# A change to a kernel

A Trainium2 kernel in raw Bass. Each change is traced through the code before it is run; then its result is given, and at the end why.

## The inputs

From the reference program:

~~~python
kernel_name = 'mk_adaln_d1_jaxref_r2_1c199f'
~~~

The reference program's inputs, by name, type and shape:

~~~text
L0_attn_x: float32 [1, 8192, 512]
L0_attn_Wq: float32 [1024, 512]
L0_attn_Wk: float32 [1024, 512]
L0_attn_Wv: float32 [1024, 512]
L0_attn_Wo: float32 [512, 1024]
L0_attn_Wg: float32 [1024, 512]
L0_attn_Wog: float32 [1024, 512]
L0_attn_Wd: float32 [16, 512]
L0_attn_bd: float32 [16]
L0_attn_norm_w: float32 [1024]
L0_ffn_W_r: float32 [512, 512]
L0_ffn_W_k: float32 [512, 512]
L0_ffn_W_v: float32 [512, 512]
L0_ffn_mu_r: float32 [512]
L0_ffn_mu_k: float32 [512]
L0_c: float32 [1, 512]
L0_wmod: float32 [512, 3072]
~~~

## The kernel

This version passes the check below. Parts that the changes do not touch are left out, as marked.

~~~python
from contextlib import ExitStack
import concourse.bass as bass
from concourse import mybir
F32 = mybir.dt.float32
F32R = mybir.dt.float32r
BF16 = mybir.dt.bfloat16
ALU = mybir.AluOpType
ACT = mybir.ActivationFunctionType
P = 128
DM = 512
HID = 1024
H = 16
DH = HID // H
TOK = 8192
CH = 128
NC = 2
T = NC * CH
NT = TOK // T
KD = DM // P
NP = HID // P
LN_EPS = 1e-5
RMS_EPS = 1.1920928955078125e-07
SA, CA, GA, SB, CB, GB = range(6)
def hold(eng, sem, value):
    if isinstance(value, int) and value <= 0:
        return
    eng.wait_ge(sem, value)
def signals(nc, ctx, prefix, names):
    return {n: ctx.enter_context(nc.semaphore(f"{prefix}_{n}")) for n in names.split()}
def three_passes(nc, out, w_hi, w_lo, x_hi, x_lo, first, last):
    nc.tensor.matmul(out, w_hi, x_hi, start=first, stop=False)
    nc.tensor.matmul(out, w_hi, x_lo, start=False, stop=False)
    return nc.tensor.matmul(out, w_lo, x_hi, start=False, stop=last)
def norm_parts(nc, ctx, name, sets):
    n = {"s": signals(nc, ctx, name, "x stats mv var_eps rstd xn")}
    for part, shape in (("x", [P, NC, DM]), ("stats", [P, sets, NC, 6]), ("mv", [P, sets, NC, 2]),
                        ("var_eps", [P, sets, NC]), ("rstd", [P, sets, NC])):
        n[part] = ctx.enter_context(nc.sbuf_tensor(f"{name}_norm_{part}", shape, F32))
    return n
def prepare(nc, t, jobs, name, norm, x_first, first=None):
    NS, NB = 4, 4
    is_mod = [len(job) == 2 for job in jobs]
    scales = [not m and job[1] is not None for m, job in zip(is_mod, jobs)]
    before = lambda flags, n: sum(flags[:n])
    banks_before = lambda n: 4 * (n - before(is_mod, n))
    with ExitStack() as ctx:
        stage = [ctx.enter_context(nc.sbuf_tensor(f"{name}_stage{n}", [P, 4, 512], F32)) for n in range(NS)]
        scaled = ctx.enter_context(nc.sbuf_tensor(f"{name}_scaled", [P, 4, 512], F32))
        sign = ctx.enter_context(nc.sbuf_tensor(f"{name}_sign", [P, 4, KD], F32))
        sums = ctx.enter_context(nc.sbuf_tensor(f"{name}_sums", [P, 2, 512], F32))
        bank = [ctx.enter_context(nc.psum_tensor(f"{name}_ps{n}", [P, 512], F32)) for n in range(NB)]
        mod_ps = [ctx.enter_context(nc.psum_tensor(f"{name}_mod{n}", [P, 512], F32)) for n in range(2)]
        s = signals(nc, ctx, name, "turned hi lo scaled read sum mod_out gate step "
                    "small filled masks exp one silu wd wd_hi mu")
        loaded = [ctx.enter_context(nc.semaphore(f"{name}_loaded{n}")) for n in range(NS)]
        if first:
            NV = 2 * KD + NP
            wd_rows = ctx.enter_context(nc.sbuf_tensor("wd_rows", [H, DM], F32))
            vec_rows = ctx.enter_context(nc.sbuf_tensor("vec_rows", [NV, P], F32))
            c_col = ctx.enter_context(nc.sbuf_tensor("c_col", [P, KD], F32))
            silu = ctx.enter_context(nc.sbuf_tensor("silu", [P, 3, KD], F32))
            wd_ps = ctx.enter_context(nc.psum_tensor("wd_ps", [P, 512], F32))
        block = ctx.enter_context(nc.Block())
        @block.sync
        def _(sp):
            for n, job in enumerate(jobs):
                if n >= NS:
                    m = n - NS
                    if scales[m]:
                        sp.wait_ge(s["scaled"], before(scales, m + 1))
                    else:
                        sp.wait_ge(s["read"], m + 1)
                sp.dma_start(stage[n % NS][:, :, :], job[0]).then_inc(loaded[n % NS], 16)
                if n == 1:
                    sp.dma_start(norm["x"][:, :, :], x_first).then_inc(norm["s"]["x"], 16)
                if n == 0 and first:
                    sp.dma_start(c_col[:, :], first["c"].rearrange("a (p t) -> (a p) t", t=KD)).then_inc(s["small"], 16)
                    sp.dma_start(wd_rows[:, :], first["wd"]).then_inc(s["small"], 16)
                    for vec, r0, rows in (("mu_r", 0, KD), ("mu_k", KD, KD), ("norm_w", 2 * KD, NP)):
                        sp.dma_start(vec_rows[r0:r0 + rows, :],
                                     first[vec].rearrange("(t p) -> t p", p=P)).then_inc(s["small"], 16)
                    sp.dma_start(t["bd"][:, :], first["bd"].rearrange("(h a) -> h a", a=1)).then_inc(s["small"], 16)
        @block.tensor
        def _(pe):
            if first:
                pe.wait_ge(s["masks"], 1)
            for n, job in enumerate(jobs):
                if is_mod[n]:
                    m = before(is_mod, n)
                    pe.wait_ge(s["sum"], KD * (m + 1))
                    hold(pe, s["mod_out"], m - 1)
                    for b in range(KD):
                        last = nc.tensor.matmul(mod_ps[m % 2][:, b:b + 1], sums[:, m % 2, b * P:(b + 1) * P],
                                                t["ones"][:, 0:1], start=True, stop=True)
                    last.then_inc(s["read"], 1)
                    continue
                if scales[n]:
                    pe.wait_ge(s["scaled"], before(scales, n + 1))
                else:
                    pe.wait_ge(loaded[n % NS], 16 * (n // NS + 1))
                src = scaled if scales[n] else stage[n % NS]
                for k in range(4):
                    m = banks_before(n) + k
                    hold(pe, s["lo"], m - NB + 1)
                    for r in range(4):
                        last = nc.tensor.transpose(bank[m % NB][:, r * P:(r + 1) * P], src[:, r, k * P:(k + 1) * P],
                                                   t["ident"][:, :])
                    if k < 3:
                        last.then_inc(s["turned"], 1)
                last.then_inc(s["read"], 1)
                if n == 1 and first:
                    pe.wait_ge(s["small"], 16 * 6)
                    for k in range(KD):
                        nc.tensor.transpose(wd_ps[:, k * H:(k + 1) * H], wd_rows[:, k * P:(k + 1) * P],
                                            t["ident"][0:H, 0:H])
                    nc.tensor.transpose(wd_ps[:, KD * H:KD * H + NV], vec_rows[:, :],
                                        t["ident"][0:NV, 0:NV]).then_inc(s["wd"], 1)
        def bank_ready(eng, n, k):
            if k < 3:
                eng.wait_ge(s["turned"], 3 * (n - before(is_mod, n)) + k + 1)
            else:
                eng.wait_ge(s["read"], n + 1)
        @block.gpsimd
        def _(pool):
            if first:
                pool.wait_ge(s["filled"], 1)
                one = t["ones"][:, :]
                nc.gpsimd.affine_select(out=t["ident"][:, :], in_=one, compare_op=ALU.is_equal, fill=0.0, base=0,
                                        pattern=[[-1, P]], channel_multiplier=1)
                nc.gpsimd.affine_select(out=t["upto"][:, :], in_=one, compare_op=ALU.is_ge, fill=0.0, base=0,
                                        pattern=[[1, P]], channel_multiplier=-1)
                nc.gpsimd.affine_select(out=t["after"][:, :], in_=one, compare_op=ALU.is_gt, fill=0.0, base=0,
                                        pattern=[[-1, P]], channel_multiplier=1).then_inc(s["masks"], 1)
            pool.wait_ge(norm["s"]["var_eps"], 1)
            nc.gpsimd.tensor_tensor(norm["rstd"][:, 0, :], norm["var_eps"][:, 0, :], t["minus_half"][:, 0:NC],
                                    ALU.pow).then_inc(norm["s"]["rstd"], 1)
            for n, job in enumerate(jobs):
                if scales[n]:
                    if before(scales, n) == 0:
                        pool.wait_ge(s["gate"], sum(1 for m, q in zip(is_mod, jobs) if m and q[1] in (GA, GB)))
                    pool.wait_ge(loaded[n % NS], 16 * (n // NS + 1))
                    earlier = [m for m in range(n) if scales[m]]
                    if earlier:
                        pool.wait_ge(s["read"], earlier[-1] + 1)
                    for r in range(4):
                        last = nc.gpsimd.tensor_scalar(scaled[:, r, :], stage[n % NS][:, r, :], job[1][:, r:r + 1],
                                                       1.0, ALU.mult, ALU.mult)
                    last.then_inc(s["scaled"], 1)
        @block.scalar
        def _(act):
            if first:
                nc.scalar.preload_act_table_set("natural_log_exp_and_others")
                act.wait_ge(s["small"], 16 * 6)
                nc.scalar.activation(silu[:, 0, :], c_col[:, :], ACT.Exp, scale=-1.0).then_inc(s["exp"], 1)
            for n, job in enumerate(jobs):
                if is_mod[n]:
                    continue
                for k, (hi, _, col_scale) in enumerate(job[2]):
                    m = banks_before(n) + k
                    bank_ready(act, n, k)
                    if col_scale is None:
                        nc.scalar.copy(hi, bank[m % NB][:, :]).then_inc(s["hi"], 1)
                    else:
                        nc.scalar.activation(hi, bank[m % NB][:, :], ACT.Copy, scale=col_scale).then_inc(s["hi"], 1)
        @block.vector
        def _(dve):
            if first:
                nc.vector.memset(t["ones"][:, :], 1.0).then_inc(s["filled"], 1)
                nc.vector.memset(t["minus_half"][:, :], -0.5)
                nc.vector.memset(t["zeros"][:, :], 0.0)
                dve.wait_ge(s["exp"], 1)
                nc.vector.tensor_scalar(silu[:, 1, :], silu[:, 0, :], 1.0, None, ALU.add).then_inc(s["one"], 1)
                dve.wait_ge(s["one"], 1)
                nc.vector.reciprocal(silu[:, 2, :], silu[:, 1, :]).then_inc(s["one"], 1)
                dve.wait_ge(s["one"], 2)
                nc.vector.tensor_tensor(t["silu_c"][:, :], c_col[:, :], silu[:, 2, :], ALU.mult).then_inc(s["silu"], 1)
                dve.wait_ge(s["masks"], 1)
                nc.vector.tensor_copy(t["after_r"][:, :], t["after"][:, :])
            def finish_mod(n):
                v, m = jobs[n][1], before(is_mod, n)
                gates = sum(1 for mod, job in zip(is_mod[:n], jobs) if mod and job[1] in (GA, GB))
                dve.wait_ge(s["read"], n + 1)
                nc.vector.tensor_copy(t["mod"][:, v, :], mod_ps[m % 2][:, 0:KD]).then_inc(s["mod_out"], 1)
                dve.wait_ge(s["mod_out"], m + 1)
                g = t["mod"][:, v, :]
                if v in (CA, CB):
                    nc.vector.tensor_scalar(t["ca1" if v == CA else "cb1"][:, :], g, 1.0, None, ALU.add)
                if v in (GA, GB):
                    nc.vector.tensor_scalar(sign[:, 0, :], g, 0.0, 2.0, ALU.is_ge, ALU.mult)
                    nc.vector.scalar_tensor_tensor(out=sign[:, 1, :], in0=g, scalar=-1.0, in1=g, op0=ALU.mult,
                                                   op1=ALU.max).then_inc(s["step"], 1)
                    dve.wait_ge(s["step"], 2 * gates + 1)
                    nc.vector.tensor_scalar(sign[:, 2, :], sign[:, 1, :], 0.25, None, ALU.max)
                    nc.vector.tensor_scalar(sign[:, 3, :], sign[:, 0, :], -1.0, None, ALU.add).then_inc(s["step"], 1)
                    dve.wait_ge(s["step"], 2 * gates + 2)
                    nc.vector.tensor_tensor(t["ga" if v == GA else "gb"][:, :], sign[:, 2, :], sign[:, 3, :],
                                            ALU.mult).then_inc(s["gate"], 1)
                    dve.wait_ge(s["gate"], gates + 1)
            unfinished = None
            for n, job in enumerate(jobs):
                if n == 2:
                    dve.wait_ge(norm["s"]["x"], 16)
                    for c in range(NC):
                        last = nc.vector.bn_stats(norm["stats"][:, 0, c, :], norm["x"][:, c, :])
                    last.then_inc(norm["s"]["stats"], 1)
                    dve.wait_ge(norm["s"]["stats"], 1)
# ... lines 207 to 209 left out
                    dve.wait_ge(norm["s"]["mv"], 1)
                    nc.vector.tensor_scalar(norm["var_eps"][:, 0, :], norm["mv"][:, 0, :, 1], LN_EPS, None,
                                            ALU.add).then_inc(norm["s"]["var_eps"], 1)
                if n == 4:
# ... lines 214 to 218 left out
                if is_mod[n]:
                    m = before(is_mod, n)
                    dve.wait_ge(loaded[n % NS], 16 * (n // NS + 1))
                    for k in range(KD):
                        rows, weight = stage[n % NS][:, k, :], t["silu_c"][:, k:k + 1]
                        if k == 0:
                            if first:
                                dve.wait_ge(s["silu"], 1)
                            nc.vector.tensor_scalar(sums[:, m % 2, :], rows, weight, None, ALU.mult).then_inc(s["sum"], 1)
                        else:
                            dve.wait_ge(s["sum"], KD * m + k)
                            nc.vector.scalar_tensor_tensor(out=sums[:, m % 2, :], in0=rows, scalar=weight, in1=sums[:, m % 2, :],
                                                           op0=ALU.mult, op1=ALU.add).then_inc(s["sum"], 1)
                    if unfinished is not None:
                        finish_mod(unfinished)
                    unfinished = n
                    continue
                if unfinished is not None:
                    finish_mod(unfinished)
                    unfinished = None
                for k, (hi, lo, col_scale) in enumerate(job[2]):
                    m = banks_before(n) + k
                    dve.wait_ge(s["hi"], m + 1)
                    if col_scale is None:
                        nc.vector.tensor_tensor(lo, bank[m % NB][:, :], hi.bitcast(F32),
                                                ALU.subtract).then_inc(s["lo"], 1)
# ... lines 245 to 260 left out
KINDS = "gqk"
USES = [(kind, b) for b in range(4) for kind in KINDS] + [("v", 0), ("v", 1)]
USES += [(kind, b) for b in range(4, NP) for kind in KINDS] + [("v", 2), ("v", 3)]
BY_ACT = [u for u in USES if u[0] != "k"]
NU, NA = len(USES), len(BY_ACT)
def attention_pass(nc, t, W, norm, x_v, o_v):
    with ExitStack() as ctx:
        def sb(name, shape, dt=F32):
            return ctx.enter_context(nc.sbuf_tensor(name, shape, dt))
        def ps(name, shape):
            return ctx.enter_context(nc.psum_tensor(name, shape, F32))
# ... lines 272 to 312 left out
        store = [ctx.enter_context(nc.semaphore(f"a_store{n}")) for n in range(2)]
        block = ctx.enter_context(nc.Block())
        def evacuated(eng, i, u):
            if u < 0:
                i, u = i - 1, u + NU
                if isinstance(i, int) and i < 0:
                    return
            kind, b = USES[u]
            if kind == "k":
                hold(eng, s["k"], NP * i + b + 1)
            else:
                hold(eng, s["by_act"], NA * i + BY_ACT.index(USES[u]) + 1)
        def proj_done(i, use):
            return NU * i + USES.index(use) + 1
        def act_done(i, use):
            return NA * i + BY_ACT.index(use) + 1
        def sp_tile(sp, i, gla, proj, prep):
            j = i - 1
            if prep:
                hold(sp, s["xT"], KD * (i + 1))
                sp.dma_start(x[:, :, :], x_v[i + 1]).then_inc(s["x"], 16)
            if gla:
                for p in range(NP):
                    sp.wait_ge(s["o"], NP * j + p + 1)
                    sp.dma_start(o_v[j, :, :, p * P:(p + 1) * P], o[:, p % 2, :, :]).then_inc(store[p % 2], 16)
        @block.sync
        def _(sp):
            sp_tile(sp, 0, False, True, True)
            sp_tile(sp, 1, True, True, True)
            with sp.Fori(2, NT - 1) as i:
                sp_tile(sp, i, True, True, True)
            sp_tile(sp, NT - 1, True, True, False)
            sp_tile(sp, NT, True, False, False)
            for n in range(2):
                sp.wait_ge(store[n], 16 * NP // 2 * NT)
# ... lines 348 to 363 left out
        def turn_x(pe, n):
            pe.wait_ge(s["xn"], NC * (n + 1))
            hold(pe, s["hT"], KD * n)
            hold(pe, s["w_new"], n)
            for k in range(KD):
                for c in range(NC):
                    last = nc.tensor.transpose(psT[:, k, c * CH:(c + 1) * CH], x[:, c, k * P:(k + 1) * P],
                                               t["ident"][:, :])
                last.then_inc(s["xT"], 1)
        def pe_tile(pe, i, gla, proj, prep):
            j = i - 1
            for p in range(NP):
                n = NP * j + p
                if gla:
# ... lines 378 to 385 left out
                    for c in range(NC):
                        cols = slice(c * CH, (c + 1) * CH)
                        last = three_passes(nc, psS[:, 2 * c:2 * c + 2, :], k_hi[:, cols], k_lo[:, cols],
                                            q_hi[:, c, :, :], q_lo[:, c, :, :], True, True)
                    last.then_inc(s["score"], 1)
# ... lines 391 to 449 left out
        def _(pe):
            turn_x(pe, 0)
            pe_tile(pe, 0, False, True, True)
            pe_tile(pe, 1, True, True, True)
            with pe.Fori(2, NT - 1) as i:
                pe_tile(pe, i, True, True, True)
            pe_tile(pe, NT - 1, True, True, False)
            pe_tile(pe, NT, True, False, False)
        def affine_h(act, n):
            hold(act, s["h_lo"], KD * n)
            for k in range(KD):
                act.wait_ge(s["xT"], KD * n + 2 * (k // 2) + 2)
                nc.scalar.activation(hT[:, k, :], psT[:, k, :], ACT.Identity, bias=t["mod"][:, SA, k:k + 1],
                                     scale=t["ca1"][:, k:k + 1]).then_inc(s["hT"], 1)
        def round_h(act, i):
            act.wait_ge(s["hT"], KD * (i + 1))
            hold(act, s["proj"], NU * i)
            for k in range(KD):
                nc.scalar.copy(h_hi[:, k, :], hT[:, k, :]).then_inc(s["h_hi"], 1)
        def copy_v(act, i, b):
            c, half = b % 2, b // 2
            act.wait_ge(s["proj"], proj_done(i, ("v", b)))
            hold(act, s["gla"], NP * (i - 1) + 4 * (half + 1))
            nc.scalar.copy(v[:, c, half * 512:(half + 1) * 512],
                           psJ[USES.index(("v", b)) % 2][:, :]).then_inc(s["by_act"], 1)
        def copy_qg(act, i, b):
            act.wait_ge(s["proj"], proj_done(i, ("g", b)))
            hold(act, s["gate2"], NP * i + b)
            nc.scalar.activation(gate[:, 0, :], psJ[USES.index(("g", b)) % 2][:, 0:T], ACT.Exp,
                                 scale=-1.0).then_inc(s["by_act"], 1)
            act.wait_ge(s["proj"], proj_done(i, ("q", b)))
            hold(act, s["gla"], NP * (i - 1) + b + 1)
            nc.scalar.copy(q[:, b, :], psJ[USES.index(("q", b)) % 2][:, 0:T]).then_inc(s["by_act"], 1)
        def round_pair(act, i, p):
            n = NP * i + p
            hold(act, s["k"], n + 1)
            act.wait_ge(s["by_act"], act_done(i, ("q", p)))
            hold(act, s["score"], n)
            nc.scalar.copy(k_hi[:, :], kg[:, p, :])
            for h in range(2):
                r = slice(h * DH, (h + 1) * DH)
                last = nc.scalar.copy(q_hi[r, :, h, :], q[r, p, :].rearrange("p (c t) -> p c t", c=NC))
            last.then_inc(s["kq_hi"], 1)
# ... lines 493 to 532 left out
        def _(act):
            affine_h(act, 0)
            act.wait_ge(s["zero"], 1)
            act_tile(act, 0, False, True, True)
            act_tile(act, 1, True, True, True)
            with act.Fori(2, NT - 1) as i:
                act_tile(act, i, True, True, True)
            act_tile(act, NT - 1, True, True, False)
            act_tile(act, NT, True, False, False)
        def norm_stats(dve, n):
            dve.wait_ge(s["x"], 16 * (n + 1))
            for c in range(NC):
                last = nc.vector.bn_stats(stats[:, c, :], x[:, c, :])
            last.then_inc(s["stats"], 1)
            dve.wait_ge(s["stats"], n + 1)
            nc.vector.memset(tick[:, 0:1], 0.0)
            for c in range(NC):
                last = nc.vector.bn_aggr(mv[:, c, :], stats[:, c, :])
            last.then_inc(s["mv"], 1)
            dve.wait_ge(s["mv"], n + 1)
            nc.vector.tensor_scalar(var_eps[:, :], mv[:, :, 1], LN_EPS, None, ALU.add).then_inc(s["var_eps"], 1)
        def norm_x(dve, n):
            dve.wait_ge(s["rstd"], n + 1)
            for c in range(NC):
                nc.vector.tensor_scalar(x[:, c, :], x[:, c, :], mv[:, c, 0:1], rstd[:, c:c + 1], ALU.subtract,
                                        ALU.mult).then_inc(s["xn"], 1)
        def rest_h(dve, i, k):
            dve.wait_ge(s["h_hi"], KD * i + k + 1)
            nc.vector.tensor_tensor(h_lo[:, k, :], hT[:, k, :], h_hi[:, k, :].bitcast(F32),
                                    ALU.subtract).then_inc(s["h_lo"], 1)
        def gate_start(dve, i, b):
            dve.wait_ge(s["by_act"], act_done(i, ("g", b)))
            nc.vector.tensor_scalar(gate[:, 1, :], gate[:, 0, :], 1.0, None, ALU.add).then_inc(s["gate1"], 1)
            dve.wait_ge(s["gate1"], NP * i + b + 1)
            nc.vector.reciprocal(gate[:, 2, :], gate[:, 1, :]).then_inc(s["gate2"], 1)
        def gate_end(dve, i, b):
            dve.wait_ge(s["gate2"], NP * i + b + 1)
            dve.wait_ge(s["proj"], proj_done(i, ("k", b)))
            hold(dve, s["gla"], NP * (i - 1) + b + 1)
            nc.vector.tensor_tensor(kg[:, b, :], psJ[USES.index(("k", b)) % 2][:, 0:T], gate[:, 2, :],
                                    ALU.mult).then_inc(s["k"], 1)
        def rest_q(dve, i, p):
            dve.wait_ge(s["kq_hi"], NP * i + p + 1)
            for h in range(2):
                r = slice(h * DH, (h + 1) * DH)
                last = nc.vector.tensor_tensor(q_lo[r, :, h, :], q[r, p, :].rearrange("p (c t) -> p c t", c=NC),
                                               q_hi[r, :, h, :].bitcast(F32), ALU.subtract)
            last.then_inc(s["q_lo"], 1)
        def dve_tile(dve, i, gla, proj, prep):
            j = i - 1
            for p in range(NP):
# ... lines 584 to 624 left out
                if p == 2 and proj:
                    dve.wait_ge(s["z"], i + 1)
                    nc.vector.tensor_scalar(zt[:, 0, :], psZ, t["bd"][:, 0:1], None, ALU.add).then_inc(s["zb"], 1)
                    dve.wait_ge(s["zb"], i + 1)
                    nc.vector.scalar_tensor_tensor(out=zt[:, 1, :], in0=zt[:, 0, :], scalar=-1.0, in1=zt[:, 0, :],
                                                   op0=ALU.mult, op1=ALU.min).then_inc(s["softin"], 1)
                if p == 3 and proj:
# ... lines 632 to 634 left out
                    dve.wait_ge(s["soft"], i + 1)
                    nc.vector.tensor_scalar(zt[:, 4, :], zt[:, 1, :], -1.0, None, ALU.mult).then_inc(s["gT"], 1)
                if p == 5 and proj:
                    dve.wait_ge(s["g_turned"], i + 1)
# ... lines 639 to 675 left out
        def _(dve):
            nc.vector.memset(state[:, :, :], 0.0)
            nc.vector.memset(mid[:, :], 0.0)
            nc.vector.memset(q_lo[:, :, :, :].bitcast(F32), 0.0)
            nc.vector.memset(q_hi[:, :, :, :].bitcast(F32), 0.0).then_inc(s["zero"], 1)
            dve.wait_ge(s["zero"], 1)
            dve_tile(dve, 0, False, True, True)
            dve_tile(dve, 1, True, True, True)
            with dve.Fori(2, NT - 1) as i:
                dve_tile(dve, i, True, True, True)
            dve_tile(dve, NT - 1, True, True, False)
            dve_tile(dve, NT, True, False, False)
        def rsqrt(pool, n):
            pool.wait_ge(s["var_eps"], n + 1)
            nc.gpsimd.tensor_tensor(rstd[:, :], var_eps[:, :], t["minus_half"][:, 0:NC], ALU.pow).then_inc(s["rstd"], 1)
        def spread_g(pool, i, p):
            if p == 0:
                pool.wait_ge(s["g"], i + 1)
            hold(pool, s["a"], NP * i + p)
            for dst, g in ((r_hi, g_hi), (r_lo, g_lo)):
                gg = g[:, :].bitcast(F32).rearrange("p (c h) -> p c h", c=NC)[:, :, 2 * p:2 * p + 2]
                last = nc.gpsimd.tensor_tensor(dst[:, :, :, :], gg.unsqueeze(3).to_broadcast([P, NC, 2, CH]),
                                               t["upto"][:, :].unsqueeze(1).unsqueeze(1).to_broadcast([P, NC, 2, CH]),
                                               ALU.mult)
            last.then_inc(s["r"], 1)
        def rest_k(pool, i, p):
            pool.wait_ge(s["kq_hi"], NP * i + p + 1)
            nc.gpsimd.tensor_tensor(k_lo[:, :], kg[:, p, :], k_hi[:, :].bitcast(F32), ALU.subtract).then_inc(s["k_lo"], 1)
# ... lines 704 to 724 left out
        def _(pool):
            pool_tile(pool, 0, False, True, True)
            pool_tile(pool, 1, True, True, True)
            with pool.Fori(2, NT - 1) as i:
                pool_tile(pool, i, True, True, True)
            pool_tile(pool, NT - 1, True, True, False)
            pool_tile(pool, NT, True, False, False)
def output_pass(nc, t, W, norm, x_v, o_v, out_v):
    with ExitStack() as ctx:
        def sb(name, shape, dt=F32):
            return ctx.enter_context(nc.sbuf_tensor(name, shape, dt))
        def ps(name, shape):
            return ctx.enter_context(nc.psum_tensor(name, shape, F32))
# ... lines 738 to 741 left out
        o = sb("o_rows", [P, NC, HID])
        og = sb("og", [P, 2, 512])
        z_hi = sb("z_hi", [P, NP, T], F32R)
        z_lo = sb("z_lo", [P, NP, T], F32R)
# ... lines 746 to 765 left out
        psK = psW + psG
        s = signals(nc, ctx, "b", "xb ol xT hT h_hi h_lo og sg sq ve3 rstd3 z tz zh zl wo x1 "
                 "st2 mv2 ve2 rstd2 xn2 xT2 h2 prev mixr xr_hi xr prevk mixk xk_hi xk last rr rs kt relu k2 ka_hi ka "
                 "kv fin1 fin keep store zero")
        s.update({"xa": norm["s"]["x"], "st1": norm["s"]["stats"], "mv1": norm["s"]["mv"],
# ... lines 771 to 788 left out
        def _(sp):
            sp.dma_start(o[:, :, :], o_v[0]).then_inc(s["ol"], 16)
            sp_tile(sp, 0, True, False, True)
            sp_tile(sp, 1, True, True, True)
            with sp.Fori(2, NT - 1) as i:
                sp_tile(sp, i, True, True, True)
            sp_tile(sp, NT - 1, True, True, False)
            sp_tile(sp, NT, False, True, False)
            sp.wait_ge(s["store"], 16 * NC * NT)
        def turn(pe, src, sem):
            for k in range(KD):
                for c in range(NC):
                    last = nc.tensor.transpose(psT[:, k, c * CH:(c + 1) * CH], src[:, c, k * P:(k + 1) * P],
                                               t["ident"][:, :])
                last.then_inc(sem, 1)
        def rows_product(bank, a_hi, a_lo, w, c, half, blocks, ready=()):
            for k in range(blocks):
                for at, eng, sem, value in ready:
                    if at == k:
                        eng.wait_ge(sem, value)
                ah, al = (a[:, k, c * CH:(c + 1) * CH] for a in (a_hi, a_lo))
                wh, wl = (a[:, k, half * 512:(half + 1) * 512] for a in w)
                last = three_passes(nc, bank[:, :], ah, al, wh, wl, k == 0, k == blocks - 1)
            return last
        def pe_tile(pe, i, att, ffn, prep):
            j = i - 1
            def turn_z(n):
                c, half = n // 2, n % 2
                pe.wait_ge(s["z"], 4 * i + n + 1)
                if n < 2:
                    pe.wait_ge(s["sg"], 4 * i + 3 + n)
                if n == 2:
                    hold(pe, s["fin1"], NC * j)
                for b in range(4):
                    last = nc.tensor.transpose(psZ[n][:, b * CH:(b + 1) * CH],
                                               o[:, c, (4 * half + b) * P:(4 * half + b + 1) * P], t["ident"][:, :])
                last.then_inc(s["tz"], 1)
            if att:
                pe.wait_ge(s["h_lo"], i + 1)
                for n in range(4):
                    if n < 2:
                        hold(pe, s["relu"], KD * (i - 1))
                    else:
                        pe.wait_ge(s["sg"], 4 * i + n - 1)
                    rows_product(psG[n % 2], h_hi, h_lo, W["og"], n // 2, n % 2, KD).then_inc(s["og"], 1)
            if att:
                turn_z(0)
# ... lines 836 to 858 left out
            if ffn:
# ... lines 860 to 862 left out
                for n in range(KD):
                    for k in range(KD):
                        wh, wl = (a[:, k, n * P:(n + 1) * P] for a in W["k2"])
                        last = three_passes(nc, psK[n][:, 0:T], wh, wl, xk_hi[:, k, :], xk_lo[:, k, :], k == 0,
                                            k == KD - 1)
                    last.then_inc(s["kt"], 1)
                pe.wait_ge(s["rs"], NC * (j + 1))
                for c in range(NC):
                    ready = [(k, pe, s["ka"], KD * j + k + 1) for k in range(KD)]
                    rows_product(psR[c], ra_hi, ra_lo, W["v2"], c, 0, KD, ready if c == 0 else ()).then_inc(s["kv"], 1)
        @block.tensor
        def _(pe):
            pe.wait_ge(s["xn"], NC)
            turn(pe, xn, s["xT"])
            pe_tile(pe, 0, True, False, True)
            pe_tile(pe, 1, True, True, True)
            with pe.Fori(2, NT - 1) as i:
                pe_tile(pe, i, True, True, True)
            pe_tile(pe, NT - 1, True, True, False)
            pe_tile(pe, NT, False, True, False)
        def affine_h(act, n, blocks):
            hold(act, s["h_lo"], n)
            for k in blocks:
                act.wait_ge(s["xT"], KD * n + 2 * (k // 2) + 2)
                nc.scalar.activation(hT[:, k, :], psT[:, k, :], ACT.Identity, bias=t["mod"][:, SA, k:k + 1],
                                     scale=t["ca1"][:, k:k + 1]).then_inc(s["hT"], 1)
        def act_tile(act, i, att, ffn, prep):
            j = i - 1
            def copy_z(n):
                c, half = n // 2, n % 2
                act.wait_ge(s["tz"], 4 * i + n + 1)
                nc.scalar.copy(z_hi[:, 4 * half:4 * half + 4, c * CH:(c + 1) * CH],
                               psZ[n][:, :].rearrange("p (b t) -> p b t", b=4)).then_inc(s["zh"], 1)
            if att:
# ... lines 897 to 899 left out
                for c in range(NC):
                    hold(act, s["sq"], NC * i + c)
                    nc.scalar.activation(og[:, :, :], o[:, c, :].rearrange("p (b d) -> p b d", b=2), ACT.Square,
                                         accum_out=ss[:, c:c + 1]).then_inc(s["sq"], 1)
                act.wait_ge(s["sq"], NC * (i + 1))
                for n in range(4):
                    act.wait_ge(s["og"], 4 * i + n + 1)
                    if n > 1:
                        act.wait_ge(s["z"], 4 * i + n - 1)
                    nc.scalar.activation(og[:, n % 2, :], psG[n % 2][:, :], ACT.Sigmoid).then_inc(s["sg"], 1)
                hold(act, s["wo"], NC * i)
                copy_z(0)
                copy_z(1)
            if ffn:
                hold(act, s["last"], j + 1)
                for k in range(KD):
                    act.wait_ge(s["xT2"], KD * j + 2 * (k // 2) + 2)
                    nc.scalar.activation(h2[:, k, 1:T + 1], psT[:, k, :], ACT.Identity, bias=t["mod"][:, SB, k:k + 1],
                                         scale=t["cb1"][:, k:k + 1]).then_inc(s["h2"], 1)
            if att:
# ... lines 920 to 928 left out
            if ffn:
                for n in range(KD):
                    act.wait_ge(s["kt"], KD * j + n + 1)
                    hold(act, s["ka"], KD * j + n - 1 if n else KD * j)
                    nc.scalar.activation(relu[:, n % 2, 0, :], psK[n][:, 0:T], ACT.Relu).then_inc(s["relu"], 1)
                    act.wait_ge(s["relu"], KD * j + n + 1)
                    nc.scalar.activation(relu[:, n % 2, 1, :], relu[:, n % 2, 0, :], ACT.Square).then_inc(s["k2"], 1)
                    if prep and n in (1, 2):
                        affine_h(act, i + 1, (n + 1,))
        @block.scalar
        def _(act):
            affine_h(act, 0, range(KD))
            act.wait_ge(s["zero"], 1)
            act_tile(act, 0, True, False, True)
            act_tile(act, 1, True, True, True)
            with act.Fori(2, NT - 1) as i:
                act_tile(act, i, True, True, True)
            act_tile(act, NT - 1, True, True, False)
            act_tile(act, NT, False, True, False)
        def row_stats(dve, which, src, n, st, m, ve):
            for c in range(NC):
                last = nc.vector.bn_stats(stats[:, which, c, :], src[:, c, :])
            last.then_inc(st, 1)
            dve.wait_ge(st, n + 1)
            nc.vector.memset(tick[:, 0:1], 0.0)
            for c in range(NC):
                last = nc.vector.bn_aggr(mv[:, which, c, :], stats[:, which, c, :])
            last.then_inc(m, 1)
            dve.wait_ge(m, n + 1)
            nc.vector.tensor_scalar(var_eps[:, which, :], mv[:, which, :, 1], LN_EPS, None, ALU.add).then_inc(ve, 1)
        def split_h(dve, n):
            dve.wait_ge(s["hT"], KD * (n + 1))
            hold(dve, s["og"], 4 * n)
            nc.vector.tensor_copy(h_hi[:, :, :], hT[:, :, :]).then_inc(s["h_hi"], 1)
            dve.wait_ge(s["h_hi"], n + 1)
            nc.vector.tensor_tensor(h_lo[:, :, :], hT[:, :, :], h_hi[:, :, :].bitcast(F32),
                                    ALU.subtract).then_inc(s["h_lo"], 1)
        def norm_first(dve, n):
            dve.wait_ge(s["rstd1"], n + 1)
            for c in range(NC):
                nc.vector.tensor_scalar(xn[:, c, :], xn[:, c, :], mv[:, 0, c, 0:1], rstd[:, 0, c:c + 1], ALU.subtract,
                                        ALU.mult).then_inc(s["xn"], 1)
        def norm_second(dve, n):
            dve.wait_ge(s["rstd2"], n + 1)
            hold(dve, s["xT2"], KD * n)
            for c in range(NC):
                nc.vector.tensor_scalar(x2n[:, c, :], x1[:, c, :], mv[:, 1, c, 0:1], rstd[:, 1, c:c + 1],
                                        ALU.subtract, ALU.mult).then_inc(s["xn2"], 1)
        def shift_mix(dve, j, m, hi, lo, s_prev, s_mix, s_hi, s_lo):
            for k in range(KD):
                last = nc.vector.tensor_scalar(prev[:, k, :], h2[:, k, 0:T], t["one_minus_mu"][:, m, k:k + 1], None,
                                               ALU.mult)
            last.then_inc(s_prev, 1)
            dve.wait_ge(s_prev, j + 1)
            for k in range(KD):
                last = nc.vector.scalar_tensor_tensor(out=mix[:, k, :], in0=h2[:, k, 1:T + 1],
                                                      scalar=t["mu"][:, m, k:k + 1], in1=prev[:, k, :],
                                                      op0=ALU.mult, op1=ALU.add)
            last.then_inc(s_mix, 1)
            dve.wait_ge(s_mix, j + 1)
            nc.vector.tensor_copy(hi[:, :, :], mix[:, :, :]).then_inc(s_hi, 1)
            dve.wait_ge(s_hi, j + 1)
            nc.vector.tensor_tensor(lo[:, :, :], mix[:, :, :], hi[:, :, :].bitcast(F32), ALU.subtract).then_inc(s_lo, 1)
        def dve_tile(dve, i, att, ffn, prep):
            j = i - 1
            if prep:
                dve.wait_ge(s["xa"], 16 * (i + 2))
                row_stats(dve, 0, xn, i + 1, s["st1"], s["mv1"], s["ve1"])
            if att:
                dve.wait_ge(s["sq"], NC * (i + 1))
                nc.vector.tensor_scalar(var_eps[:, 2, :], ss[:, :], 1.0 / HID, RMS_EPS, ALU.mult,
                                        ALU.add).then_inc(s["ve3"], 1)
                for n in range(4):
                    c, half = n // 2, n % 2
                    dve.wait_ge(s["sg"], 4 * i + n + 1)
                    rows = o[:, c, half * 512:(half + 1) * 512]
                    nc.vector.tensor_tensor(rows, rows, og[:, n % 2, :], ALU.mult).then_inc(s["z"], 1)
                hold(dve, s["wo"], NC * i)
                for n in range(4):
                    c, half = n // 2, n % 2
                    dve.wait_ge(s["zh"], 4 * i + n + 1)
                    d = (slice(None), slice(4 * half, 4 * half + 4), slice(c * CH, (c + 1) * CH))
                    nc.vector.tensor_tensor(z_lo[d], psZ[n][:, :].rearrange("p (b t) -> p b t", b=4),
                                            z_hi[d].bitcast(F32), ALU.subtract).then_inc(s["zl"], 1)
            if ffn:
                dve.wait_ge(s["h2"], KD * (j + 1))
                hold(dve, s["kv"], NC * j)
                shift_mix(dve, j, 0, ra_hi, ra_lo, s["prev"], s["mixr"], s["xr_hi"], s["xr"])
                hold(dve, s["kt"], KD * j)
                dve.wait_ge(s["xr"], j + 1)
                shift_mix(dve, j, 1, xk_hi, xk_lo, s["prevk"], s["mixk"], s["xk_hi"], s["xk"])
                dve.wait_ge(s["xk"], j + 1)
                nc.vector.tensor_copy(h2[:, :, 0:1], h2[:, :, T:T + 1]).then_inc(s["last"], 1)
            if prep:
                norm_first(dve, i + 1)
            if att:
                dve.wait_ge(s["rstd3"], i + 1)
                dve.wait_ge(s["xb"], 16 * (i + 1))
                for c in range(NC):
                    dve.wait_ge(s["wo"], NC * i + c + 1)
                    nc.vector.scalar_tensor_tensor(out=x1[:, c, :], in0=psW[c][:, :], scalar=rstd[:, 2, c:c + 1],
                                                   in1=x1[:, c, :], op0=ALU.mult, op1=ALU.add).then_inc(s["x1"], 1)
                dve.wait_ge(s["x1"], NC * (i + 1))
                row_stats(dve, 1, x1, i, s["st2"], s["mv2"], s["ve2"])
            if ffn:
                dve.wait_ge(s["rr"], NC * (j + 1))
                for n in range(KD):
                    dve.wait_ge(s["k2"], KD * j + n + 1)
                    nc.vector.tensor_copy(ra_hi[:, n, :], relu[:, n % 2, 1, :]).then_inc(s["ka_hi"], 1)
                    dve.wait_ge(s["ka_hi"], KD * j + n + 1)
                    nc.vector.tensor_tensor(ra_lo[:, n, :], relu[:, n % 2, 1, :], ra_hi[:, n, :].bitcast(F32),
                                            ALU.subtract).then_inc(s["ka"], 1)
            if prep:
                split_h(dve, i + 1)
            if att:
                norm_second(dve, i)
            if ffn:
                for c in range(NC):
                    dve.wait_ge(s["kv"], NC * j + c + 1)
                    nc.vector.tensor_tensor(r[:, c, :], psR[c][:, :], r[:, c, :], ALU.mult).then_inc(s["fin1"], 1)
                    dve.wait_ge(s["fin1"], NC * j + c + 1)
                    nc.vector.tensor_tensor(r[:, c, :], x1_old[:, c, :], r[:, c, :], ALU.add).then_inc(s["fin"], 1)
            if att:
                hold(dve, s["fin"], NC * i)
                nc.vector.tensor_copy(x1_old[:, :, :], x1[:, :, :]).then_inc(s["keep"], 1)
        @block.vector
        def _(dve):
            nc.vector.memset(h2[:, :, 0:1], 0.0).then_inc(s["zero"], 1)
            dve.wait_ge(s["zero"], 1)
            nc.vector.memset(tick[:, 0:1], 0.0).then_inc(s["last"], 1)
            split_h(dve, 0)
            dve_tile(dve, 0, True, False, True)
            dve_tile(dve, 1, True, True, True)
            with dve.Fori(2, NT - 1) as i:
                dve_tile(dve, i, True, True, True)
            dve_tile(dve, NT - 1, True, True, False)
            dve_tile(dve, NT, False, True, False)
        def rsqrt(pool, which, n, ready, done):
            pool.wait_ge(ready, n + 1)
            nc.gpsimd.tensor_tensor(rstd[:, which, :], var_eps[:, which, :], t["minus_half"][:, 0:NC],
                                    ALU.pow).then_inc(done, 1)
        def pool_tile(pool, i, att, ffn, prep):
            if prep:
                rsqrt(pool, 0, i + 1, s["ve1"], s["rstd1"])
            if att:
                rsqrt(pool, 2, i, s["ve3"], s["rstd3"])
                rsqrt(pool, 1, i, s["ve2"], s["rstd2"])
        @block.gpsimd
        def _(pool):
            pool_tile(pool, 0, True, False, True)
            pool_tile(pool, 1, True, True, True)
            with pool.Fori(2, NT - 1) as i:
                pool_tile(pool, i, True, True, True)
            pool_tile(pool, NT - 1, True, True, False)
def adaln_gla_block(nc, x, wq, wk, wv, wo, wg, wog, wd, bd, norm_w, w_r, w_k, w_v, mu_r, mu_k, c, wmod, out):
    o_rows = nc.dram_tensor("o_rows_dram", (TOK, HID), F32).ap()
    x_v = x.rearrange("a (i c p) d -> (a i) p c d", c=NC, p=CH)
    out_v = out.rearrange("a (i c p) d -> (a i) p c d", c=NC, p=CH)
    o_v = o_rows.rearrange("(i c p) d -> i p c d", c=NC, p=CH)
    with ExitStack() as ctx:
        t = {}
        for name, shape, dt in (
            ("ones", [P, P], F32), ("ident", [P, P], F32), ("upto", [P, P], F32), ("after", [P, P], F32),
            ("after_r", [P, P], F32R), ("zeros", [P, 1], F32), ("minus_half", [P, 4], F32), ("bd", [H, 1], F32),
            ("mu", [P, 2, KD], F32), ("one_minus_mu", [P, 2, KD], F32), ("norm_w", [P, NP], F32),
            ("silu_c", [P, KD], F32), ("mod", [P, 6, KD], F32), ("ca1", [P, KD], F32), ("cb1", [P, KD], F32),
            ("ga", [P, KD], F32), ("gb", [P, KD], F32), ("wd_hi", [P, KD, H], F32R), ("wd_lo", [P, KD, H], F32R),
        ):
            t[name] = ctx.enter_context(nc.sbuf_tensor(f"c_{name}", shape, dt))
        small = {"c": c, "wd": wd, "bd": bd, "mu_r": mu_r, "mu_k": mu_k, "norm_w": norm_w}
        wmod_v = wmod.rearrange("(p t) (v n) -> v p t n", t=KD, v=6)
        def pair(ctx2, name, blocks, width):
            return [ctx2.enter_context(nc.sbuf_tensor(f"w_{name}_{part}", [P, blocks, width], F32R))
                    for part in ("hi", "lo")]
        def rows(w, n):
            return w.rearrange("(n r p) d -> n p r d", r=4, p=P)[n]
        with ExitStack() as first:
            W = {name: pair(first, name, KD, HID) for name in "qgkv"}
            jobs = []
            for name, w in (("q", wq), ("g", wg), ("k", wk), ("v", wv)):
                for n in range(2):
                    cols = [(*(a[:, k, n * 512:(n + 1) * 512] for a in W[name]), None) for k in range(KD)]
                    jobs.append((rows(w, n), None, cols))
                if name == "g":
                    jobs += [(wmod_v[v], v) for v in (SA, CA)]
            norm = norm_parts(nc, first, "an", 1)
            prepare(nc, t, jobs, "p", norm, x_v[0], small)
            attention_pass(nc, t, W, norm, x_v, o_v)
        with ExitStack() as second:
            W = {"og": pair(second, "og", KD, HID), "o": pair(second, "o", NP, DM)}
            for name in ("r", "k2", "v2"):
                W[name] = pair(second, name, KD, DM)
            cols = {name: [(*(a[:, k, :] for a in W[name]), None) for k in range(KD)] for name in ("r", "k2", "v2")}
            og, o = [], []
            for n in range(2):
                og.append((rows(wog, n), None, [(*(a[:, k, n * 512:(n + 1) * 512] for a in W["og"]), None)
                                                for k in range(KD)]))
                o.append((wo.rearrange("(r p) (n d) -> n p r d", p=P, n=2)[n], t["ga"],
                          [(*(a[:, 4 * n + k, :] for a in W["o"]), t["norm_w"][:, 4 * n + k:4 * n + k + 1])
                           for k in range(4)]))
            mod = {v: (wmod_v[v], v) for v in (GA, GB, SB, CB)}
            jobs = [mod[GA], mod[GB], og[0], o[0], og[1], o[1], mod[SB], (rows(w_v, 0), t["gb"], cols["v2"]),
                    mod[CB], (rows(w_r, 0), None, cols["r"]), (rows(w_k, 0), None, cols["k2"])]
            norm = norm_parts(nc, second, "bn", 3)
            prepare(nc, t, jobs, "s", norm, x_v[0])
            output_pass(nc, t, W, norm, x_v, o_v, out_v)
_INS = ["L0_attn_x", "L0_attn_Wq", "L0_attn_Wk", "L0_attn_Wv", "L0_attn_Wo", "L0_attn_Wg", "L0_attn_Wog", "L0_attn_Wd",
        "L0_attn_bd", "L0_attn_norm_w", "L0_ffn_W_r", "L0_ffn_W_k", "L0_ffn_W_v", "L0_ffn_mu_r", "L0_ffn_mu_k", "L0_c",
        "L0_wmod"]
def kernel(**inputs):
    import numpy as _np
    import concourse.bacc as _bacc
    from concourse import mybir as _mybir
    from concourse.bass_utils import run_bass_kernel_spmd as _run
    nc = _bacc.Bacc("TRN2", target_bir_lowering=False, num_devices=1)
    arrays, args = {}, []
    for name in _INS:
        a = _np.ascontiguousarray(inputs[name])
        arrays[f"in_{name}_dram"] = a
        args.append(nc.dram_tensor(f"in_{name}_dram", a.shape, _mybir.dt.from_np(a.dtype), kind="ExternalInput").ap())
    out = nc.dram_tensor("out_0_dram", (1, TOK, DM), _mybir.dt.float32, kind="ExternalOutput").ap()
    adaln_gla_block(nc, *args, out)
    r = _run(nc, [arrays], core_ids=[0])
    return r.results[0]["out_0_dram"]
~~~

## The check

Each version is built for the chip and then run in the instruction-level simulator with its race detector on. The run must end, and the outputs must be finite and agree with the reference within bounds. A version can fail by a data race, a semaphore race, a deadlock, NaN or inf, wrong values, a read of memory that it has not written, or a refusal by the build. The simulator fills memory that was never written with NaN and refuses most reads of bytes that still belong to an earlier tile.

## Change 1, to the kernel above

~~~diff
--- before.py
+++ after.py
@@ -1127,8 +1127,8 @@
                           [(*(a[:, 4 * n + k, :] for a in W["o"]), t["norm_w"][:, 4 * n + k:4 * n + k + 1])
                            for k in range(4)]))
             mod = {v: (wmod_v[v], v) for v in (GA, GB, SB, CB)}
-            jobs = [mod[GA], mod[GB], og[0], o[0], og[1], o[1], mod[SB], (rows(w_v, 0), t["gb"], cols["v2"]),
-                    mod[CB], (rows(w_r, 0), None, cols["r"]), (rows(w_k, 0), None, cols["k2"])]
+            jobs = [mod[GA], mod[GB], og[0], og[1], o[0], (rows(w_r, 0), None, cols["r"]), o[1], (rows(w_k, 0), None, cols["k2"]),
+                    (rows(w_v, 0), t["gb"], cols["v2"]), mod[SB], mod[CB]]
             norm = norm_parts(nc, second, "bn", 3)
             prepare(nc, t, jobs, "s", norm, x_v[0])
             output_pass(nc, t, W, norm, x_v, o_v, out_v)
~~~

### Trace

1. The diff has one hunk, the `jobs` list of the second `prepare` (name "s", `first=None`). Old order: GA, GB, og0, o0, og1, o1, SB, v2, CB, r, k2. New order: 0 GA, 1 GB, 2 og0, 3 og1, 4 o0, 5 r, 6 o1, 7 k2, 8 v2, 9 SB, 10 CB. It touches `stage` slots n%4, the single `scaled` buffer, `bank[m % 4]`, `sums` and `mod_ps` by m%2, and the semaphores loaded, read, turned, scaled, hi, lo, sum, mod_out and gate. No shape changes.

2. Derived flags: `is_mod` is true at 0, 1, 9, 10 and `scales` at 4, 6, 8. `banks_before` gives 0, 4, 8, 12, 16, 20, 24 for jobs 2..8.

3. Can a stage slot be overwritten early? Loads 4 to 7 wait `read` >= 1, 2, 3, 4. `read` for a mod job comes after PE's `pe.wait_ge(s["sum"], KD * (m + 1))`, so DVE has finished its stage reads. Load 8 reuses o0's slot and waits `scaled` >= 1. Load 9 waits `read` >= 6 (r). Load 10 waits `scaled` >= 2 (o1). Slot 2 holds og0, o1, CB, and its reader waits 16, 32, 48. Each load follows the previous reader, so this closes.

4. Is `scaled` reused safely? Pool for job 6 waits `earlier[-1] + 1` = 5 on `read`; for job 8 it waits 7. PE waits `scaled` >= 1, 2, 3 at jobs 4, 6, 8. The wait `s["read"], earlier[-1] + 1` closes it.

5. Are the gates ready before the scaling? Pool's first scaled job is n=4, where `before(scales, n) == 0`, and it waits `gate` >= 2. DVE runs `finish_mod(0)` at n=1 (gates=0) and `finish_mod(1)` at n=2 (gates=1), each incrementing `gate`. Step waits are 1, 2, then 3, 4. Neither depends on job 4, so there is no cycle, and `gb` is ready long before job 8.

6. Banks: job 2, k=0 has m=0; k=3 signals through `read` >= 3. Job 5, k=0 has `turned` target 3*(5-2)+1 = 10, after the nine increments of jobs 2, 3, 4. The last, job 8, k=3, has m=27, holds `lo` >= 24 and uses `read` >= 9. ACT and DVE skip the same mod jobs as PE. These counts agree.

7. Scales travel inside each job tuple, so o0 and o1 keep their `norm_w` columns and v2 keeps `t["gb"]`. The destinations W are unaffected by order. The n==2 and n==4 norm work sits before the kind test; lines 214 to 218 are left out, but the index 4 is reached in either list.

8. The trailing mods: at n=9, m=2, `sums[:, 0, :]` is rewritten. Its earlier PE reader, job 0, was waited for by `finish_mod(0)`. SB is computed, `unfinished` is None, and becomes 9. PE's hold is `mod_out` >= 1, met. At n=10, m=3, `sums[:, 1, :]` is written; `sum` reaches 16. Then `if unfinished is not None: finish_mod(unfinished)` finishes job 9, and `unfinished = n; continue` leaves 10 pending. PE's hold for job 10 is `mod_out` >= 2, met by GA and GB. No hang.

9. Who finishes job 10? `finish_mod` is called in print from two places: inside the next mod iteration, and at the start of the next non-mod job. Both need a following job, and n=10 is last. In the old list CB at 8 was finished at 9, and the first `prepare` ends with v1, so no earlier list ended in a mod. Lines 245 to 260, the rest of the DVE block, are left out; a flush after the loop could only stand there, and the printed lines show none.

10. What follows without it? `t["mod"][:, CB, :]` and `t["cb1"]` are written only in `finish_mod`. `c_cb1` is a tensor allocated once, outside both passes, and in the first pass only SA and CA are finished. So its bytes have no other printed writer. In `output_pass`, ACT reads them at the first `ffn` tile: `scale=t["cb1"][:, k:k + 1]`, at i=1. That is a read of never-written memory. PE's increment of `read` to 11 would simply have no waiter.

11. SB itself is finished at n=10, before the block ends, so `bias=t["mod"][:, SB, k:k + 1]` is supplied. `sign` and `mod_ps` are not crossed by other users.

12. Weighing: slot, bank and gate counts all close. The one fault on the printed lines is deterministic: the pending last mod is never evacuated, so `cb1` is unwritten when ACT reads it. The remaining doubt is a flush in the left-out lines, with which the version would pass. The forecast is a read of unwritten memory, with NaN as its close neighbour.

Verdict before the run: it reads memory that it has not written, or goes out of bounds (chance of passing: 36 in 100).

### Result

The version read memory that it had not written, or went out of bounds.

~~~text
RuntimeError: Attempt to read data for sbuf tensor c_cb1 (id: 20) accessed memory that's uninitialized
~~~

## Trying a fix

Steps 9 and 10 found it: `c_cb1` in the message is `t["cb1"]`, unwritten because CB, job 10, ends the list with `finish_mod(10)` never called. The mod branch must finish a mod job itself when it is last; that keeps the new order.

~~~diff
--- before.py
+++ after.py
@@ -233,4 +233,7 @@
                         finish_mod(unfinished)
                     unfinished = n
+                    if n == len(jobs) - 1:
+                        finish_mod(n)
+                        unfinished = None
                     continue
                 if unfinished is not None:
~~~

`finish_mod(10)` waits `read` >= 11, which PE supplies after `sum` reaches 16, and `mod_out` goes from 3 to its own target 4, so nothing cycles. CB touches neither `step` nor `gate`. The first `prepare` ends in a v job and keeps its instructions. A second fault of the new order, hidden behind the unwritten `c_cb1`, is the remaining risk; the printed slot, bank and gate counts close, so a pass is likely. Chance of passing: 91 in 100.

The patched version passed the check.

The pass confirms that `finish_mod(10)` was what the new list lacked, and that no second fault lay behind it for this check; the patched version was not run on a chip. It cures the fault and keeps the whole new order. The last mod now has no later job's work between its `sum` steps and its wait on `read`; that order is needed here. The same function serves both passes, so no other printed place needs mending.

## Why change 1 failed

The deciding rule comes from the code: `prepare` holds one mod job pending, and its DVE loop finished it only when a following job came. The message supplies the uninitialized read.

Before the change, `(rows(w_r, 0), None, cols["r"])` at n=9 followed `mod[CB]` at n=8 and called `finish_mod(8)`.

A chip would be harmed too (not run): the code never computes 1 + CB, so `h2` would be scaled by whatever the bytes held.

The trace in hindsight. Step 9 decided the case by asking who finishes job 10, and step 10 followed the missing call to its effect. These counts of steps 2, 6 and 8 hold: `scales` true at 4, 6 and 8, the last bank index m=27 with `lo` >= 24, and `sum` reaching 16.

Step 9 rested on left-out lines, since "a flush after the loop could only stand there", and step 12 kept that doubt open. The failing run settles it: nothing there writes all of what the pending job owed. The message names the tensor but no instruction, so the ACT reader of step 10 is likely, not shown. That run says nothing about what would follow in `h2`, because the check stopped at the read. The patched version passed with the slot, bank and gate counts of steps 3 to 6 unchanged.

To carry over. When a job list is reordered under a loop that finishes each item in a later iteration, check that the last deferred item still has a successor or a flush after the loop, and name the writer of every value it should leave behind.
